# A change to a kernel

A Trainium2 kernel in raw Bass. Each change is traced through the code before it is run; then its result is given, and at the end why.

## The inputs

From the reference program:

~~~python
kernel_name = 'mk_xattn_seq_d2_seqx_r4_44d6f7'
~~~

The reference program's inputs, by name, type and shape:

~~~text
x: float32 [2, 512, 320]
ctx_768: float32 [2, 1024, 192]
L0_xattn_Wq: float32 [320, 320]
L0_xattn_Wk: float32 [192, 320]
L0_xattn_Wv: float32 [192, 320]
L0_xattn_Wq_ca: float32 [4, 320]
L0_xattn_Wk_ca: float32 [192, 320]
L0_xattn_Wv_ca: float32 [192, 320]
L0_xattn_Wout: float32 [320, 320]
L0_xattn_b_out: float32 [320]
L1_xattn_n1_g: float32 [320]
L1_xattn_n1_b: float32 [320]
L1_xattn_q1: float32 [320, 320]
L1_xattn_k1: float32 [320, 320]
L1_xattn_v1: float32 [320, 320]
L1_xattn_o1_w: float32 [320, 320]
L1_xattn_o1_b: float32 [320]
L1_xattn_n2_g: float32 [320]
L1_xattn_n2_b: float32 [320]
L1_xattn_q2: float32 [320, 320]
L1_xattn_k2: float32 [192, 320]
L1_xattn_v2: float32 [192, 320]
L1_xattn_o2_w: float32 [320, 320]
L1_xattn_o2_b: float32 [320]
L1_xattn_n3_g: float32 [320]
L1_xattn_n3_b: float32 [320]
L1_xattn_ff_w1: float32 [320, 2560]
L1_xattn_ff_b1: float32 [2560]
L1_xattn_ff_w2: float32 [1280, 320]
L1_xattn_ff_b2: float32 [320]
~~~

## The kernel

This version passes the check below. Parts that the changes do not touch are left out, as marked.

~~~python
import numpy as np
import concourse.bass as bass
from concourse import mybir
F32 = mybir.dt.float32
F32R = mybir.dt.float32r
ALU = mybir.AluOpType
ACT = mybir.ActivationFunctionType
AX = mybir.AxisListType
B, SQ, D = 2, 512, 320
SK, DC = 1024, 192
TOK = B * SQ
TT = TOK // 128
FTILES = [(0, 128), (128, 128), (256, 64)]
KF = len(FTILES)
CT, CP = 2, 96
NCA = 4
UQ = DC
H0, D0 = 8, 40
H1, D1 = 20, 16
# ... lines 20 to 24 left out
SLOTS = 4
SBANKS = (4, 5, 6)
W0, W1 = D0 + 2, D1 + 1
V0, V1 = H0 * W0 + 64 - W0, H1 * W1 + 32 - W1
OBANK = 7
class Attention:
    def __init__(self, name, heads, d, width, stack, nq, qt, keys, lead):
        self.name, self.heads, self.d = name, heads, d
        self.width = width
        self.g = 128 // width
        self.pairs = self.g // 2
        self.groups = B * heads // self.g
        self.stack, self.inner = stack, self.g // stack
        self.rows = 3 * d
        self.nq, self.qt, self.nqt = nq, qt, nq // qt
        self.keys = keys
        self.row = SK if keys > SQ else SQ
        self.kt = -(-keys // 128)
        self.size = [min(128, keys - 128 * t) for t in range(self.kt)]
        self.chunks = [(c, min(512, keys - c)) for c in range(0, keys, 512)]
        self.items = [(stack * i + e, q, c) for i in range(self.inner) for q in range(self.nqt)
                      for c in range(len(self.chunks)) for e in range(stack)]
        self.per_step = len(self.items) // self.kt
        self.lead = lead
        self.cols = self.g * self.nqt
        self.scale = float(d) ** -0.5
        assert len(self.items) % self.kt == 0
    def base(self, j):
        return 64 * (j % self.stack)
    def column(self, j, q):
# ... lines 55 to 61 stand in the diff
        self.a, self.n, self.number = a, n, number
        self.turn = number % SLOTS
class Stream:
    def __init__(self, name, attentions, number):
        self.name = name
        self.groups = []
        for a in attentions:
            for n in range(a.groups):
                self.groups.append(Group(a, n, number + len(self.groups)))
        self.steps = [(i, t) for i, g in enumerate(self.groups) for t in range(g.a.kt)]
        self.first_step, self.first_pair, pairs, k = {}, {}, 0, 0
        self.item_use, self.flip_use = {}, {}
        for s, (i, t) in enumerate(self.steps):
# ... lines 75 to 84 left out
        self.lead = self.groups[0].a.lead
    def pairs_to(self, i):
        return self.first_pair[i] + self.groups[i].a.kt * self.groups[i].a.pairs
    def chunks_at(self, s):
        reach = [s0 + self.groups[i].a.lead for s0, (i, t) in enumerate(self.steps[:s + 1])]
        before = max([self.lead - 1] + reach[:-1])
# ... lines 91 to 98 left out
S_FIRST = Stream("first", (A_MAIN, A_CA), 0)
S_SELF = Stream("self", (A_SELF,), 16)
S_CROSS = Stream("cross", (A_CROSS,), 26)
def build(nc, ins, out_dram):
    at = [16512]
    def place(name, shape, dt=F32, offset=None):
        size = int(np.prod(shape[1:])) * 4
        if offset is None:
            offset = at[0]
            at[0] += -(-size // 32) * 32
        return nc.alloc_sbuf_tensor_at(name, shape, dt, offset=offset)
    def region(size):
        start = at[0]
        at[0] += size
        return start
    ident = place("ident", [128, 128])
# ... lines 115 to 120 stand in the diff
    w_s2 = place("w_s2", [128, KF, D])
    w_pad_b = place("w_pad_b", [128, 5, D])
    w_pad_a = place("w_pad_a", [128, 5, D])
    act_high = place("act_high", [128, KF, TOK], F32R, offset=first_weight)
    act_low = place("act_low", [128, KF, TOK], F32R, offset=at[0])
# ... lines 126 to 141 stand in the diff
    probs = place("probs", [128, PRING, 2, SQ], F32, offset=r2 + 49152)
# ... lines 143 to 150 stand in the diff
    w2_raw = place("w2_raw", [128, FT, D], F32, offset=r1)
    w1_low = place("w1_low", [128, KF, 2 * FF], F32R, offset=r2)
    w1_high = place("w1_high", [128, KF, 2 * FF], F32R, offset=r2 + 30720)
    ff_low = place("ff_low", [128, FT, SQ], F32R, offset=r2 + 61440)
    ff_high = place("ff_high", [128, FT, SQ], F32R, offset=r2 + 81920)
    w2_low = place("w2_low", [128, FT, D], F32R, offset=r1)
    w2_high = place("w2_high", [128, FT, D], F32R, offset=r1 + 12800)
    gelu = place("gelu", [128, 2, SQ], F32, offset=r1 + 25600)
    split = place("split", [128, RING, 2, SQ], F32R, offset=r2 + 49152)
    ep3 = place("ep3", [32, B, SQ], offset=r2 + 65536)
    maxp = place("maxp", [128, SLOTS, 32])
    negm = place("negm", [128, SLOTS, 16])
    msplit = place("msplit", [16, SLOTS, 2, 128], F32R)
    r5 = region(2048)
    turned = place("turned", [128, SQ], offset=r5)
    recip = place("recip", [128, 32])
    ca_nat = place("ca_nat", [NCA, B, DC], offset=r5)
    r6 = region(3072)
    xhat = place("xhat", [128, 2, 384], offset=r6)
    wqca = place("wqca", [NCA, D], offset=r6)
    q2t = place("q2t", [128, KF, UQ], offset=r6)
    stats = place("stats", [128, 6])
    mv = place("mv", [128, TT, 2])
    rstd = place("rstd", [128, TT])
    std = place("std", [128, TT])
# ... lines 176 to 184 stand in the diff
        return nc.dram_tensor(name, shape, F32, kind="Internal").ap()
    q0_d, x0_d = dram("q0_d", [2, B * D, SQ]), dram("x0_d", [2, B * D, SQ])
    k0_d, cq_d = dram("k0_d", [2, B * D, SK]), dram("cq_d", [2, B * D, UQ])
    q1_d, k1_d = dram("q1_d", [2, B * D, SQ]), dram("k1_d", [2, B * D, SQ])
    q2_d, k2_d = dram("q2_d", [2, B * D, SQ]), dram("k2_d", [2, B * D, SK])
    count = [0]
    def sem(name):
        count[0] += 1
        return nc.alloc_semaphore(name)
    loads = {
        "a": [(act_t[:, :, 0:SQ], ins["x_t"][:, :, 0:SQ]), (w_s0[:], ins["Wq"])],
# ... lines 196 to 207 stand in the diff
    def rows_of(dst, b, m, c, n):
        f0, fn = FTILES[m]
        return dst[:, b * D + f0:b * D + f0 + fn, c:c + n].rearrange("t f n -> f t n")
    def feat_job(w, parts, ktiles, src, m, b, c, n, dst):
        f0, fn = FTILES[m]
        return dict(kind="s", mm=[(w[0:p, k, f0:f0 + fn], src(k, p)) for k, p in zip(range(ktiles), parts)],
                    m=fn, n=n, src=None, dst=rows_of(dst, b, m, c, n))
    XP = [128, 128, 64]
    CPS = [CP, CP]
    def x_cols(b):
        return lambda k, p: act_t[0:p, k, b * SQ:(b + 1) * SQ]
    def c_cols(b, c):
        return lambda k, p: ctx_t[0:p, k, b * SK + c:b * SK + c + 512]
    def v_job(mm, layer, dst, tile):
        return dict(kind="v", mm=mm, layer=layer, src=None, dst=dst[:, tile, :])
    C_FROM = KF
    def q0_jobs(b):
        return [feat_job(w_s0, XP, KF, x_cols(b), m, b, 0, SQ, q0_d) for m in range(KF)]
    def key_jobs(w, dst, b):
        return [feat_job(w, CPS, CT, c_cols(b, c), m, b, c, 512, dst) for c in (0, 512) for m in range(KF)]
    def value_jobs(w, layer, dst, b):
        return [v_job([(ctx_t[0:CP, k, b * SK + t * 128:b * SK + t * 128 + 128], w[0:CP, k, :]) for k in range(CT)],
                      layer, dst, b * 8 + t) for t in range(8)]
# ... lines 231 to 244 stand in the diff
            for m in range(KF):
# ... lines 246 to 260 stand in the diff
        def __init__(self, name, jobs, banks=(0, 1, 2, 3), vbanks=(4, 5)):
            self.banks, self.vbanks = banks, vbanks
            self.jobs, ns, nv, nm = [], 0, 0, 0
            for at_, j in enumerate(jobs):
                j["at"] = at_
                if j["kind"] == "s":
                    j["i"], ns = ns, ns + 1
                    if j["mm"]:
                        nm += 1
                        j["mm_count"] = nm
                else:
                    j["i"], nv = nv, nv + 1
                    if j["mm"]:
                        nm += 1
                        j["mm_count"] = nm
                self.jobs.append(j)
# ... lines 277 to 282 stand in the diff
        def wait_stored(self, eng):
            for s in range(RING):
                n = len(range(s, self.ns, RING))
                if n:
                    eng.wait_ge(self.stored[s], 16 * n)
# ... lines 288 to 295 stand in the diff
        return ph.jobs[x * n // of:(x + 1) * n // of]
    def split_bank(ph, j):
        return PS[0:j["m"], ph.banks[j["i"] % len(ph.banks)], 0:j["n"]]
    def value_bank(ph, j):
        return PS[:, ph.vbanks[j["i"] % 2], 0:D]
# ... lines 301 to 305 left out
    def pe_projection(pe, ph, jobs=None):
        nb = len(ph.banks)
        for j in ph.jobs if jobs is None else jobs:
            inputs_in(pe, ph, j)
            if not j["mm"]:
                continue
            if j["kind"] == "s":
                if j["i"] >= nb:
                    pe.wait_ge(ph.low, j["i"] - nb + 1)
# ... lines 315 to 319 left out
            for k, (w, a) in enumerate(j["mm"]):
                mm = nc.tensor.matmul(o, w, a, start=(k == 0), stop=(k == len(j["mm"]) - 1))
            mm.then_inc(ph.product, 1)
    def heads_of(v, heads, w):
        return v[:, 0:heads * w].rearrange("p (h w) -> p h w", w=w)
    def act_projection(act, ph):
        for j in ph.jobs:
            inputs_in(act, ph, j)
            if j["mm"]:
                act.wait_ge(ph.product, j["mm_count"])
            i = j["i"]
            if j["kind"] == "s":
                if i >= RING:
                    act.wait_ge(ph.stored[i % RING], 16 * (i // RING))
                nc.scalar.copy(split[0:j["m"], i % RING, 0, 0:j["n"]],
                               split_bank(ph, j) if j["mm"] else j["src"]).then_inc(ph.high, 1)
            else:
                s = value_bank(ph, j)
                if j["layer"] == 0:
                    v, o = s.rearrange("p (h d) -> p h d", d=D0), heads_of(j["dst"], H0, W0)
                    nc.scalar.copy(o[:, :, 1:32], v[:, :, 0:31])
                    nc.scalar.copy(o[:, :, 33:42], v[:, :, 31:40]).then_inc(ph.padded, 1)
                else:
                    nc.scalar.copy(heads_of(j["dst"], H1, W1)[:, :, 1:W1],
                                   s.rearrange("p (h d) -> p h d", d=D1)).then_inc(ph.padded, 1)
    def dve_projection(dve, ph, jobs=None):
        for j in ph.jobs if jobs is None else jobs:
            if j["kind"] == "s":
                i = j["i"]
                dve.wait_ge(ph.high, i + 1)
                nc.vector.tensor_tensor(split[0:j["m"], i % RING, 1, 0:j["n"]],
                                        split_bank(ph, j) if j["mm"] else j["src"],
                                        split[0:j["m"], i % RING, 0, 0:j["n"]].bitcast(F32),
                                        ALU.subtract).then_inc(ph.low, 1)
    def sp_projection(sp, ph, jobs=None):
        for j in ph.jobs if jobs is None else jobs:
            i = j["i"]
            if j["kind"] == "s":
# ... lines 358 to 366 stand in the diff
        n = st.name
        st.score = sem(f"{n}_score")
        st.score_free = sem(f"{n}_score_free")
        st.neg_ready = sem(f"{n}_neg_ready")
        st.m_high = sem(f"{n}_m_high")
        st.pair = sem(f"{n}_pair")
        st.exp = sem(f"{n}_exp")
        st.used = sem(f"{n}_used")
        st.out_read = sem(f"{n}_out_read")
# ... lines 376 to 383 stand in the diff
            if g.a is A_CA:
                g.place = g.n
                g.q_t = q_sl[g.n // 2][:, 512 * (g.n % 2):512 * (g.n % 2) + 512]
                g.k_t = k_sl[g.n // 2][:, 1024 * (g.n % 2):1024 * (g.n % 2) + 1024]
            else:
                s = g.number % SLOTS
# ... lines 390 to 393 left out
            g.loads, g.m_loads = brought[g.place], m_brought[g.turn]
# ... lines 395 to 400 left out
    def sp_load_q(sp, g):
        a = g.a
        for e in range(a.stack):
            r0 = (g.n * a.stack + e) * a.d * a.inner
            both = a.qd[:, r0:r0 + a.d * a.inner, :].rearrange("s (d i) n -> s d (i n)", i=a.inner)
# ... lines 406 to 409 left out
    def sp_load_k(sp, g):
        a = g.a
        for e in range(a.stack):
            r0 = (g.n * a.stack + e) * a.d * a.inner
            both = a.kd[:, r0:r0 + a.d * a.inner, :].rearrange("s (d i) n -> s d (i n)", i=a.inner)
# ... lines 415 to 418 left out
    def sp_load_m(sp, st, i):
# ... lines 420 to 423 left out
        for e in range(a.stack):
            for part in range(2):
                f = a.base(e) + a.rows + part
                sp.dma_start(g.q_t[f:f + 1, 0:cols * a.qt].bitcast(F32).rearrange("o (c n) -> o c n", n=a.qt),
                             msplit[e * cols:(e + 1) * cols, g.turn, part, 0:a.qt].bitcast(F32)).then_inc(
                    m_loaded[g.turn], 16)
    def sp_load(sp, st, i):
        sp_load_k(sp, st.groups[i])
        sp_load_q(sp, st.groups[i])
    def sp_first(sp):
# ... lines 434 to 451 stand in the diff
            if i == nm - 1:
                sp_load_m(sp, st, nm + 1)
            sp.wait_ge(st.pair, st.pairs_to(i))
            if i + SLOTS < nm:
                sp_load(sp, st, i + SLOTS)
            else:
                c = nm + 2 * (i + SLOTS - nm)
                sp_load(sp, st, c)
                sp_load(sp, st, c + 1)
        for i in range(nm + 2, len(st.groups)):
            sp_load_m(sp, st, i)
    def sp_self(sp):
# ... lines 464 to 476 stand in the diff
                sp.wait_ge(st.pair, st.pairs_to(i))
# ... lines 478 to 484 stand in the diff
        sp_projection(sp, crossp)
# ... lines 486 to 497 stand in the diff
                sp.wait_ge(st.pair, st.pairs_to(i))
                sp_load(sp, st, i + SLOTS)
    def pe_attention(pe, st, side=None):
        pe.sem_inc(st.used, PRING)
        def item(i, m):
# ... lines 503 to 506 left out
            if m == 0:
                pe.wait_ge(q_loaded[g.place], g.loads)
# ... lines 509 to 511 left out
            nc.tensor.matmul(PS[0:a.qt, SBANKS[k % 3], 0:cn],
# ... lines 513 to 515 left out
        def flip(i):
# ... lines 517 to 521 left out
            nc.tensor.transpose(PS[0:a.cols, SBANKS[k % 3], 0:a.qt], negm[0:a.qt, g.turn, 0:a.cols],
                                ident[0:a.qt, 0:a.qt]).then_inc(st.score, 1)
        def maxima(chunks, part=0, of=1):
            for c in chunks:
                ended, items = st.chunk(c)
                for i, m in items[part * len(items) // of:(part + 1) * len(items) // of]:
# ... lines 528 to 530 left out
        def scores(i, t, p):
# ... lines 532 to 538 left out
            for half in range(2):
                j = 2 * p + half
                f = a.base(j)
                mm = nc.tensor.matmul(PS[0:sz, 2 * (x % 2) + half, 0:a.nq],
                                      k_view(g)[f:f + a.rows + 2, j // a.stack, t * 128:t * 128 + sz],
                                      q_view(g)[f:f + a.rows + 2, j // a.stack, :], start=True, stop=True)
            mm.then_inc(st.pair, 1)
        def values(i, t, p):
# ... lines 547 to 549 left out
            if t == 0 and p == 0:
                pe.wait_ge(st.out_read, i + 1)
                if a is A_CA and g.n == 0:
# ... lines 553 to 555 left out
            per = a.groups // B
            tile = g.n // per * (a.row // 128) + t
            for half in range(2):
                j = 2 * p + half
                h = g.n % per * a.g + j
                mm = nc.tensor.matmul(PS[w * j:w * j + w, OBANK, 0:a.nq],
                                      a.vc[0:sz, tile, a.vw * h:a.vw * h + w],
                                      probs[0:sz, x % PRING, half, 0:a.nq],
                                      start=(t == 0), stop=(t == a.kt - 1), tile_position=(0, w * j))
            mm.then_inc(st.used, 1)
        for x in range(st.lead):
            maxima([x])
# ... lines 568 to 574 stand in the diff
            for p in range(st.groups[0].a.pairs):
                scores(*st.steps[s], p)
        if one:
            for s in range(0, len(st.steps), 2):
                for u in (s, s + 1):
# ... lines 580 to 592 left out
    def act_attention(act, st):
        act.sem_inc(st.exp, 2)
        x = 0
        for i, t in st.steps:
            a = st.groups[i].a
            for p in range(a.pairs):
                act.wait_ge(st.pair, x + 1)
                act.wait_ge(st.used, x + 1)
                nc.scalar.activation(probs[0:a.size[t], x % PRING, :, 0:a.nq],
                                     PS[0:a.size[t], 2 * (x % 2):2 * (x % 2) + 2, 0:a.nq],
                                     ACT.Exp, scale=a.scale).then_inc(st.exp, 1)
                x += 1
    def dve_attention(dve, st, side=None):
# ... lines 606 to 624 left out
        def halve(i):
# ... lines 626 to 629 left out
            src = PS[0:a.cols, SBANKS[k % 3], 0:a.qt]
            nc.vector.tensor_copy(msplit[0:a.cols, g.turn, 0, 0:a.qt], src).then_inc(st.m_high, 1)
# ... lines 632 to 649 left out
        def normalise(i, part):
# ... lines 651 to 654 left out
            if part == 0:
# ... lines 656 to 659 left out
                nc.vector.transpose(turned[:, 0:a.nq], PS[:, OBANK, 0:a.nq]).then_inc(st.out_read, 1)
# ... lines 661 to 667 left out
            elif part == 3:
                dve.wait_ge(st.norm, 2 * i + 2)
                nc.vector.transpose(a.dest[:, g.n, 0:a.nq], turned[:, 0:a.nq]).then_inc(a.out_done, 1)
# ... lines 671 to 676 left out
        for part in range(4):
            normalise(len(st.groups) - 1, part)
    x_blank, x_filled = sem("x_blank"), sem("x_filled")
    def pool_blank(v, heads, w, ones):
        nc.gpsimd.memset(v[:, :, heads * w:], 0.0)
        for c in ones:
            o = nc.gpsimd.memset(v[:, :, 0:heads * w].rearrange("p t (h w) -> p t h w", w=w)[:, :, :, c:c + 1], 1.0)
        return o
    def pool_x_values(pool):
        pool.wait_ge(second.low, second.ns)
        pool_blank(vxc, H0, W0, (0, 32)).then_inc(x_blank, 1)
        pool.wait_ge(x_blank, 1)
        pool.wait_ge(loaded_x, 16)
# ... lines 690 to 694 left out
    def pool_rows_first(pool):
        for s in range(SLOTS):
            m = nc.gpsimd.memset(k_sl[s][96:128, :].bitcast(F32), 1.0)
        m.then_inc(first_ones, 1)
        pool.wait_ge(first_ones, 1)
    def pool_rows_stacked(pool):
        st = S_FIRST
        pool.wait_ge(st.used, PRING + st.all_pairs)
        pool_blank(v1c, H1, W1, (0,)).then_inc(v1_set, 1)
        pool.wait_ge(v1_set, 1)
# ... lines 705 to 707 left out
        m.then_inc(stack_ones, 1)
        pool.wait_ge(stack_ones, 1)
    ca_prod, ca_evac = sem("ca_prod"), sem("ca_evac")
    ca_chain = sem("ca_chain")
    ca_ready = sem("ca_ready")
    def pe_ca_weights(pe):
        pe.wait_ge(first.low, first.ns)
        for i, w in enumerate((w_kca, w_vca)):
            for m, (f0, fn) in enumerate(FTILES):
                for k in range(CT):
                    both = ctx_t[0:CP, k, :].rearrange("p (b s) -> p b s", b=B)[:, :, SK - NCA:SK]
                    mm = nc.tensor.matmul(PS[0:fn, i, 8 * m:8 * m + 8], w[0:CP, k, f0:f0 + fn], both,
                                          start=(k == 0), stop=(k == CT - 1))
            mm.then_inc(ca_prod, 1)
        pe.wait_ge(ca_evac, 4)
        for b in range(B):
            for m, (f0, fn) in enumerate(FTILES):
                mm = nc.tensor.matmul(PS[0:32, 2 + b, 0:D], vbd[0:fn, b, m, :, :].rearrange("p h t -> p (h t)"),
                                      w_s1[0:fn, m, :], start=(m == 0), stop=(m == KF - 1))
            mm.then_inc(ca_prod, 1)
    def dve_ca_weights(dve):
# ... lines 729 to 737 left out
        for b in range(B):
            dve.wait_ge(ca_prod, 2 + b + 1)
            nc.vector.tensor_copy(vw[:, b, :], PS[0:32, 2 + b, 0:D]).then_inc(ca_evac, 1)
    def pe_ca_tail(pe):
        for b in range(B):
            pe.wait_ge(A_CA.out_done, A_CA.groups)
            if b:
                pe.wait_ge(ca_ready, 5 * b)
            for m, (f0, fn) in enumerate(FTILES):
                for g in range(4):
                    mm = nc.tensor.matmul(PS[0:fn, m, 0:UQ], w_pad_b[:, g, f0:f0 + fn], ca_t[:, b * 4 + g, :],
                                          start=(g == 0), stop=(g == 3))
                mm.then_inc(ca_prod, 1)
            pe.wait_ge(ca_ready, 5 * b + 3)
            for h in range(2):
                for m, (f0, fn) in enumerate(FTILES):
                    mm = nc.tensor.matmul(PS[0:CP, 3, 32 * h:32 * h + 32], q2t[0:fn, m, 96 * h:96 * h + 96],
                                          kbd[0:fn, b, m, :, :].rearrange("p h t -> p (h t)"),
                                          start=(m == 0), stop=(m == KF - 1))
            mm.then_inc(ca_prod, 1)
            pe.wait_ge(ca_evac, 6 + 2 * b + 2)
            for h in range(2):
                mm = nc.tensor.matmul(PS[0:32, 4, 0:SQ], p3[:, b, h, :], onehot[:, h, :],
                                      start=(h == 0), stop=(h == 1))
            mm.then_inc(ca_prod, 1)
    def act_ca_tail(act):
        for b in range(B):
            for m, (f0, fn) in enumerate(FTILES):
                act.wait_ge(ca_prod, 4 + 5 * b + m + 1)
                nc.scalar.copy(q2t[0:fn, m, :], PS[0:fn, m, 0:UQ]).then_inc(ca_ready, 1)
            act.wait_ge(ca_evac, 6 + 2 * b + 1)
            nc.scalar.activation(p3[:, b, :, :], s3[:, :, :], ACT.Exp, scale=A_CA.scale).then_inc(ca_ready, 1)
            act.wait_ge(ca_prod, 4 + 5 * b + 5)
            nc.scalar.copy(ep3[:, b, :], PS[0:32, 4, 0:SQ]).then_inc(ca_ready, 1)
    def dve_ca_tail(dve):
        for b in range(B):
# ... lines 774 to 784 left out
            nc.vector.tensor_reduce(recip[0:CP, 16:32], e, AX.X, ALU.add).then_inc(ca_chain, 1)
            dve.wait_ge(ca_chain, 3 * b + 2)
            nc.vector.reciprocal(recip[0:CP, 0:16], recip[0:CP, 16:32]).then_inc(ca_chain, 1)
            dve.wait_ge(ca_chain, 3 * b + 3)
            nc.vector.tensor_tensor(e, e, recip[0:CP, 0:16].rearrange("p (g o) -> p g o", o=1)
                                    .to_broadcast([CP, 16, NCA]), ALU.mult).then_inc(ca_evac, 1)
    class Join:
        def __init__(self, groups, w, bias, norm, ca):
            self.groups, self.w, self.bias, self.norm, self.ca = groups, w, bias, norm, ca
            self.doubled = norm == 2
            self.ftiles = [(0, 128), (128, 128), (256, 128)] if self.doubled else FTILES
            self.base = norm * TT
            self.end = self.base + TT
        biased = sem("join_biased")
        product = sem("join_product")
        added = sem("join_added")
        chain = sem("join_chain")
        root = sem("join_root")
        normed = sem("join_normed")
        flipped = sem("join_flipped")
        ready = sem("join_ready")
    join0 = Join(4, w_pad_a, 0, 0, True)
    join1 = Join(5, w_pad_b, 1, 1, False)
    join2 = Join(5, w_pad_a, 2, 2, False)
    def pool_bias(pool, jn):
        for t in range(TT):
            o = nc.gpsimd.tensor_tensor(resid[:, t, :], resid[:, t, :], brows[:, jn.bias, :], ALU.add)
        o.then_inc(jn.biased, 1)
    def pe_join(pe, jn, a):
        pe.wait_ge(a.out_done, a.groups)
        if jn.ca:
            pe.wait_ge(ca_ready, 10)
        def product(t):
            b, c = t // 4, (t % 4) * 128
# ... lines 819 to 825 stand in the diff
            mm.then_inc(jn.product, 1)
        def flip(t):
            pe.wait_ge(jn.normed, jn.base + t + 1)
            if t >= 4:
                pe.wait_ge(jn.ready, jn.base + t - 3)
            for m, (f0, fn) in enumerate(jn.ftiles):
                mm = nc.tensor.transpose(PS[0:fn, 4 + t % 4, 128 * m:128 * m + 128], xhat[:, t % 2, f0:f0 + fn],
                                         ident[:, :])
            mm.then_inc(jn.flipped, 1)
        for t in range(TT + 2):
            if t < TT:
                product(t)
            if t >= 2:
                flip(t - 2)
    def dve_join(dve, jn):
        dve.wait_ge(jn.biased, jn.norm + 1)
        for t in range(TT):
            dve.wait_ge(jn.product, jn.base + t + 1)
            nc.vector.tensor_tensor(resid[:, t, :], PS[:, t % 4, 0:D], resid[:, t, :], ALU.add).then_inc(jn.added, 1)
            dve.wait_ge(jn.added, jn.base + t + 1)
            nc.vector.bn_stats(stats[:, :], resid[:, t, :]).then_inc(jn.chain, 1)
            dve.wait_ge(jn.chain, 3 * (jn.base + t) + 1)
            nc.vector.bn_aggr(mv[:, t, :], stats[:, :]).then_inc(jn.chain, 1)
            dve.wait_ge(jn.chain, 3 * (jn.base + t) + 2)
            dve.wait_ge(jn.root, jn.base + t + 1)
            nc.vector.reciprocal(rstd[:, t:t + 1], std[:, t:t + 1]).then_inc(jn.chain, 1)
            dve.wait_ge(jn.chain, 3 * (jn.base + t) + 3)
            if t >= 2:
                dve.wait_ge(jn.flipped, jn.base + t - 1)
# ... lines 855 to 857 left out
            nc.vector.tensor_scalar(xhat[:, t % 2, 0:D], resid[:, t, :], mv[:, t, 0:1], rstd[:, t:t + 1],
                                    ALU.subtract, ALU.mult).then_inc(jn.normed, 1)
    def act_join(act, jn):
        def flipped(t):
            act.wait_ge(jn.flipped, jn.base + t + 1)
# ... lines 863 to 867 left out
            o.then_inc(jn.ready, 1)
        for t in range(TT + 1):
            if t < TT:
                act.wait_ge(jn.chain, 3 * (jn.base + t) + 2)
                nc.scalar.activation(std[:, t:t + 1], mv[:, t, 1:2], ACT.Sqrt, bias=eps[:, :]).then_inc(jn.root, 1)
            if t:
                flipped(t - 1)
    w1_loaded, w2_loaded = sem("w1_loaded"), sem("w2_loaded")
    ff_product, ff_gelu, ff_inner = sem("ff_product"), sem("ff_gelu"), sem("ff_inner")
    split_high, split_low = sem("split_high"), sem("split_low")
    ff_biased, ff_down, ff_out, out_stored = sem("ff_biased"), sem("ff_down"), sem("ff_out"), sem("out_stored")
# ... lines 879 to 903 left out
    def act_split(act, kind, x):
        raw, high, low = ff_parts(kind, x)
# ... lines 906 to 911 left out
        if kind == "act":
            act.wait_ge(join2.ready, join2.end)
# ... lines 914 to 916 left out
    def dve_split(dve, kind, x):
        raw, high, low = ff_parts(kind, x)
        dve.wait_ge(split_high, is_split(kind, x))
        nc.vector.tensor_tensor(low, raw, high.bitcast(F32), ALU.subtract).then_inc(split_low, 1)
# ... lines 921 to 923 left out
    def pe_ff(pe):
        def up(i):
# ... lines 926 to 933 left out
            for part in range(2):
                f0 = part * FF + m * 128
                for n, (w, k, a) in enumerate(UP_TERMS):
                    mm = nc.tensor.matmul(PS[:, 2 * (i % 2) + part, :], w[:, k, f0:f0 + 128], a[:, k, cols],
                                          start=(n == 0), stop=(n == len(UP_TERMS) - 1))
            mm.then_inc(ff_product, 1)
        def down(t):
# ... lines 941 to 945 left out
            for m in range(FT):
                for n, (a, w) in enumerate(((ff_high, w2_high), (ff_high, w2_low), (ff_low, w2_high))):
                    mm = nc.tensor.matmul(PS[:, 4 + t % 4, 0:D], a[:, m, rows], w[:, m, :],
                                          start=(m == 0 and n == 0), stop=(m == FT - 1 and n == 2))
            mm.then_inc(ff_down, 1)
# ... lines 951 to 959 left out
        for part in BEFORE:
# ... lines 961 to 971 left out
    def dve_ff(dve):
        def result(t):
            dve.wait_ge(ff_down, t + 1)
            nc.vector.tensor_tensor(resid[:, t, :], PS[:, 4 + t % 4, 0:D], resid[:, t, :], ALU.add).then_inc(ff_out, 1)
        for part in BEFORE:
            dve_split(dve, *part)
        for i in range(B * FT):
# ... lines 979 to 984 left out
            nc.vector.scalar_tensor_tensor(out=ff_raw[:, m, :], in0=PS[:, 2 * (i % 2), :],
                                           scalar=params[:, 18 + m:19 + m], in1=gelu[:, i % 2, :],
                                           op0=ALU.add, op1=ALU.mult).then_inc(ff_inner, 1)
            for part in after_inner(i):
                dve_split(dve, *part)
# ... lines 990 to 992 left out
    pads_set = sem("pads_set")
    block = nc.Block()
    with block:
        @block.sync
        def _(sp):
            for dst, part in loads["a"]:
                sp.dma_start(dst, part).then_inc(loaded_a, 16)
            for dst, part in loads["c"]:
                sp.dma_start(dst, part).then_inc(loaded_c, 16)
            for dst, part in loads["d"]:
                sp.dma_start(dst, part).then_inc(loaded_d, 16)
            sp_projection(sp, first)
# ... lines 1005 to 1017 stand in the diff
            sp.dma_start(w1_raw[:], ins["ff_w1"]).then_inc(w1_loaded, 16)
            sp.wait_ge(join2.product, join2.end)
            sp.dma_start(w2_raw[:], ins["ff_w2"]).then_inc(w2_loaded, 16)
            for t in range(TT):
                sp.wait_ge(ff_out, t + 1)
                sp.dma_start(out_dram[t * 128:(t + 1) * 128, :], resid[:, t, :]).then_inc(out_stored, 16)
            sp.wait_ge(out_stored, 16 * TT)
        @block.tensor
        def _(pe):
            pe.wait_ge(loaded_a, ALL_A)
            pe_projection(pe, first)
            pe.wait_ge(loaded_d, ALL_D)
            pe_ca_weights(pe)
            pe.wait_ge(ca_evac, 6)
            pe.wait_ge(first.padded, first.nv)
            pe_attention(pe, S_FIRST, side=second)
            pe.wait_ge(S_FIRST.out_read, 1 + len(S_FIRST.groups))
# ... lines 1035 to 1051 stand in the diff
        def _(act):
            act.wait_ge(loaded_a, ALL_A)
            act.wait_ge(pads_set, 1)
            act_projection(act, first)
            first.wait_stored(act)
            act_projection(act, second)
            second.wait_stored(act)
            act_attention(act, S_FIRST)
            act.wait_ge(loaded_b, ALL_B)
# ... lines 1061 to 1077 stand in the diff
        @block.vector
        def _(dve):
            dve.wait_ge(loaded_a, ALL_A)
            dve_projection(dve, first)
            dve.wait_ge(loaded_d, ALL_D)
            dve_ca_weights(dve)
            dve_attention(dve, S_FIRST, side=second)
# ... lines 1085 to 1100 stand in the diff
            pool.wait_ge(loaded_b, ALL_B)
            pool_bias(pool, join0)
# ... lines 1103 to 1111 stand in the diff
            for t in range(TT):
                o = nc.gpsimd.tensor_tensor(resid[:, t, :], resid[:, t, :], brows[:, 3, :], ALU.add)
            o.then_inc(ff_biased, 1)
def kernel(**inputs):
    import numpy as _np
# ... lines 1117 to 1164 left out
        "q2": tiles(i[L1 + "q2"][:, by1]), "k2": tiles(i[L1 + "k2"][:, by1], CP), "v2": tiles(i[L1 + "v2"], CP),
# ... lines 1166 to 1181 left out
~~~

## The check

Each version is built for the chip and then run in the instruction-level simulator with its race detector on. The run must end, and the outputs must be finite and agree with the reference within bounds. A version can fail by a data race, a semaphore race, a deadlock, NaN or inf, wrong values, a read of memory that it has not written, or a refusal by the build. The simulator fills memory that was never written with NaN and refuses most reads of bytes that still belong to an earlier tile.

## Change 1, to the kernel above

~~~diff
--- before.py
+++ after.py
@@ -55,7 +55,7 @@
         return (j % self.stack * self.inner + j // self.stack) * self.nqt + q
 A_MAIN = Attention("main", H0, D0, 64, 1, SQ, 128, SK - NCA, 13)
 A_CA = Attention("ca", H0, D0, 64, 1, UQ, 96, SQ, 10)
-A_SELF = Attention("self", H1, D1, 32, 2, SQ, 128, SQ, 7)
+A_SELF = Attention("self", H1, D1, 32, 2, SQ, 128, SQ, 8)
 A_CROSS = Attention("cross", H1, D1, 32, 2, SQ, 128, SK, 12)
 class Group:
     def __init__(self, a, n, number):
@@ -115,6 +115,7 @@
     params = place("params", [128, 38])
     brows = place("brows", [128, 4, D])
     onehot = place("onehot", [CP, 2, SQ])
+    hmask = place("hmask", [128, KF, H0 * NCA])
     first_weight = at[0]
     w_s0 = place("w_s0", [128, KF, D])
     w_s1 = place("w_s1", [128, KF, D])
@@ -126,16 +127,16 @@
     at_act = at[0]
     act_t = place("act_t", [128, KF, TOK])
     resid = place("resid", [128, TT, D])
-    r1 = region(32768)
+    r1 = region(max(16384 + 4 * 2560 + 2 * 2560, 20480 + 6144))
     ctx_t = place("ctx_t", [CP, CT, B * SK], offset=r1)
     w_k0 = place("w_k0", [CP, CT, D], offset=r1 + 16384)
     w_v0 = place("w_v0", [CP, CT, D], offset=r1 + 18944)
-    w_k2 = place("w_k2", [CP, CT, D], offset=r1 + 22528)
-    w_v2 = place("w_v2", [CP, CT, D], offset=r1 + 25088)
-    w_kca = place("w_kca", [CP, CT, D], offset=r1 + 27648)
-    w_vca = place("w_vca", [CP, CT, D], offset=r1 + 30208)
-    hmask = place("hmask", [128, KF, H0 * NCA], offset=r1 + 21504)
-    ca_t = place("ca_t", [128, 8, UQ], offset=r1 + 16384)
+    w_k2 = place("w_k2", [CP, CT, D], offset=r1 + 21504)
+    w_v2 = place("w_v2", [CP, CT, D], offset=r1 + 24064)
+    w_kca = place("w_kca", [CP, CT, D], offset=r1 + 26624)
+    w_vca = place("w_vca", [CP, CT, D], offset=r1 + 29184)
+    out_t = place("out_t", [128, 10, SQ], offset=r1)
+    ca_t = place("ca_t", [128, 8, UQ], offset=r1 + 20480)
     r2 = region(SLOTS * 12288 + PRING * 4096 + 22912 + 22720)
     q_sl = [place(f"q_sl{s}", [128, 1024], F32R, offset=r2 + 12288 * s) for s in range(SLOTS)]
     k_sl = [place(f"k_sl{s}", [128, 2048], F32R, offset=r2 + 12288 * s + 4096) for s in range(SLOTS)]
@@ -143,8 +144,6 @@
     v0c = place("v0c", [128, 2 * 8, V0], offset=r2 + 65536)
     v2c = place("v2c", [128, 2 * 8, V1], offset=r2 + 88448)
     v1c = place("v1c", [128, 2 * 4, V1], offset=r2 + 65536 + 11456)
-    out_a = place("out_a", [128, 10, SQ], offset=r2 + 88448)
-    out_b = place("out_b", [128, 10, SQ], offset=r2 + 65536)
     vxc = place("vxc", [128, 2 * 4, V0], offset=at_act)
     w1_raw = place("w1_raw", [128, KF, 2 * FF], F32, offset=r2)
     ff_raw = place("ff_raw", [128, FT, SQ], F32, offset=r2 + 61440)
@@ -176,9 +175,9 @@
     eps = place("eps", [128, 1])
     kbd = place("kbd", [128, B, KF, H0, NCA])
     vbd = place("vbd", [128, B, KF, H0, NCA])
-    vw = place("vw", [32, B, D], offset=r1 + 27648)
-    p3 = place("p3", [CP, B, 2, 32], offset=r1 + 30208)
-    s3 = place("s3", [CP, 2, 32], offset=r1 + 30720)
+    vw = place("vw", [32, B, D], offset=r1 + 26624)
+    p3 = place("p3", [CP, B, 2, 32], offset=r1 + 29184)
+    s3 = place("s3", [CP, 2, 32], offset=r1 + 29696)
     assert at[0] <= 229344, at[0]
     PS = nc.alloc_psum_tensor("PS", [128, 8, 512], F32)
     def dram(name, shape):
@@ -196,12 +195,13 @@
         "c": [(ctx_t[:, :, 0:SK], ins["ctx_t"][:, :, 0:SK]), (w_k0[:], ins["Wk"]), (w_v0[:], ins["Wv"])],
         "d": [(act_t[:, :, SQ:TOK], ins["x_t"][:, :, SQ:TOK]), (ctx_t[:, :, SK:B * SK], ins["ctx_t"][:, :, SK:B * SK]),
               (wqca[:], ins["Wq_ca"]), (ca_nat[:], ins["ca"]), (w_kca[:], ins["Wk_ca"]), (w_vca[:], ins["Wv_ca"]),
-              (w_s1[:], ins["Wout"]), (hmask[:], ins["hmask"]), (ident[:], ins["ident"])],
+              (w_s1[:], ins["Wout"]), (hmask[:], ins["hmask"]), (ident[:], ins["ident"]),
+              (w_k2[:], ins["k2"]), (w_v2[:], ins["v2"])],
         "b": [(onehot[:], ins["onehot"]), (params[:], ins["params"]), (w_pad_b[:], ins["Wq_g"]),
               (w_pad_a[:], ins["Wout_g"]), (brows[:].rearrange("p a d -> p (a d)"), ins["brows"].partition_broadcast(128)),
-              (w_s2[:], ins["v1"]), (w_k2[:], ins["k2"]), (w_v2[:], ins["v2"])],
+              (w_s2[:], ins["v1"])],
     }
-    loaded_x = sem("loaded_x")
+    loaded_x, loaded_w = sem("loaded_x"), sem("loaded_w")
     loaded_a, loaded_b = sem("loaded_a"), sem("loaded_b")
     loaded_c, loaded_d = sem("loaded_c"), sem("loaded_d")
     ALL_A, ALL_B, ALL_C, ALL_D = (16 * len(loads[n]) for n in "abcd")
@@ -231,14 +231,20 @@
     def first_jobs():
         return q0_jobs(0) + key_jobs(w_k0, k0_d, 0) + value_jobs(w_v0, 0, v0c, 0)
     def second_jobs():
-        jobs = q0_jobs(1) + key_jobs(w_k0, k0_d, 1)
+        split_jobs = q0_jobs(1) + key_jobs(w_k0, k0_d, 1)
         for b in range(B):
-            jobs += [dict(kind="s", mm=None, m=FTILES[m][1], n=SQ, src=x_cols(b)(m, FTILES[m][1]),
-                          dst=rows_of(x0_d, b, m, 0, SQ)) for m in range(KF)]
+            split_jobs += [dict(kind="s", mm=None, m=FTILES[m][1], n=SQ, src=x_cols(b)(m, FTILES[m][1]),
+                                dst=rows_of(x0_d, b, m, 0, SQ)) for m in range(KF)]
         for b in range(B):
-            jobs += [dict(kind="s", mm=[(wqca[:, FTILES[m][0]:FTILES[m][0] + FTILES[m][1]], ca_nat[:, b, :])],
-                          m=FTILES[m][1], n=UQ, src=None, dst=rows_of(cq_d, b, m, 0, UQ)) for m in range(KF)]
-        return jobs + value_jobs(w_v0, 0, v0c, 1)
+            split_jobs += [dict(kind="s", mm=[(wqca[:, FTILES[m][0]:FTILES[m][0] + FTILES[m][1]], ca_nat[:, b, :])],
+                                m=FTILES[m][1], n=UQ, src=None, dst=rows_of(cq_d, b, m, 0, UQ)) for m in range(KF)]
+        split_jobs += key_jobs(w_k2, k2_d, 0) + key_jobs(w_k2, k2_d, 1)
+        whole_jobs = value_jobs(w_v0, 0, v0c, 1) + value_jobs(w_v2, 1, v2c, 0) + value_jobs(w_v2, 1, v2c, 1)
+        jobs = []
+        for i, j in enumerate(split_jobs):
+            jobs.append(j)
+            jobs += whole_jobs[i * len(whole_jobs) // len(split_jobs):(i + 1) * len(whole_jobs) // len(split_jobs)]
+        return jobs
     def self_jobs():
         jobs = []
         for b in range(B):
@@ -246,15 +252,13 @@
                 jobs.append(feat_job(w_s0, XP, KF, x_cols(b), m, b, 0, SQ, q1_d))
                 jobs.append(feat_job(w_s1, XP, KF, x_cols(b), m, b, 0, SQ, k1_d))
         return jobs
-    def self_side_jobs():
+    def self_value_jobs():
         jobs = []
         for b in range(B):
             for t in range(4):
                 jobs.append(v_job([(act_t[0:p, k, (b * 4 + t) * 128:(b * 4 + t + 1) * 128], w_s2[0:p, k, :])
                                    for k, p in enumerate(XP)], 1, v1c, b * 4 + t))
-        return jobs + key_jobs(w_k2, k2_d, 0)
-    def cross_side_jobs():
-        return key_jobs(w_k2, k2_d, 1) + value_jobs(w_v2, 1, v2c, 0) + value_jobs(w_v2, 1, v2c, 1)
+        return jobs
     def cross_jobs():
         return [feat_job(w_s0, XP, KF, x_cols(b), m, b, 0, SQ, q2_d) for b in range(B) for m in range(KF)]
     class Projection:
@@ -277,6 +281,8 @@
             self.ns, self.nv = ns, nv
             self.product = sem(name + "_product")
             self.padded = sem(name + "_padded") if nv else None
+            if not ns:
+                return
             self.high = sem(name + "_high")
             self.low = sem(name + "_low")
             self.stored = [sem(f"{name}_stored{s}") for s in range(RING)]
@@ -288,8 +294,7 @@
     first = Projection("first", first_jobs())
     second = Projection("second", second_jobs(), (0, 1, 2), (3, OBANK))
     selfp = Projection("selfp", self_jobs())
-    selfv = Projection("selfv", self_side_jobs(), (0, 1, 2), (3, OBANK))
-    crossv = Projection("crossv", cross_side_jobs(), (0, 1, 2), (3, OBANK))
+    selfv = Projection("selfv", self_value_jobs(), (), (3, OBANK))
     crossp = Projection("crossp", cross_jobs())
     def share(ph, x, of):
         n = len(ph.jobs)
@@ -358,9 +363,9 @@
                 sp.wait_ge(ph.low, i + 1)
                 sp.dma_start(j["dst"], split[0:j["m"], i % RING, :, 0:j["n"]].bitcast(F32)).then_inc(
                     ph.stored[i % RING], 16)
-    for a, (qd, kd, vc, vw_, dest) in ((A_MAIN, (q0_d, k0_d, v0c, W0, out_a)), (A_CA, (cq_d, x0_d, vxc, W0, ca_t)),
-                                       (A_SELF, (q1_d, k1_d, v1c, W1, out_a)),
-                                       (A_CROSS, (q2_d, k2_d, v2c, W1, out_b))):
+    for a, (qd, kd, vc, vw_, dest) in ((A_MAIN, (q0_d, k0_d, v0c, W0, out_t)), (A_CA, (cq_d, x0_d, vxc, W0, ca_t)),
+                                       (A_SELF, (q1_d, k1_d, v1c, W1, out_t)),
+                                       (A_CROSS, (q2_d, k2_d, v2c, W1, out_t))):
         a.qd, a.kd, a.vc, a.vw, a.dest = qd, kd, vc, vw_, dest
         a.out_done = sem(f"{a.name}_out_done")
     for st in (S_FIRST, S_SELF, S_CROSS):
@@ -376,8 +381,7 @@
         st.norm = sem(f"{n}_norm")
     q_loaded = [sem(f"q_loaded{s}") for s in range(2 * SLOTS)]
     m_loaded = [sem(f"m_loaded{s}") for s in range(SLOTS)]
-    first_ones, stack_ones = sem("first_ones"), sem("stack_ones")
-    v1_set, v2_set = sem("v1_set"), sem("v2_set")
+    first_ones, stack_ones, v1_set = sem("first_ones"), sem("stack_ones"), sem("v1_set")
     brought, m_brought = [0] * (2 * SLOTS), [0] * SLOTS
     for st in (S_FIRST, S_SELF, S_CROSS):
         for g in st.groups:
@@ -434,18 +438,18 @@
         st = S_FIRST
         first.wait_stored(sp)
         sp.wait_ge(first_ones, 1)
-        for i in range(SLOTS):
-            sp_load(sp, st, i)
-        sp.dma_start(resid[:], ins["x"]).then_inc(loaded_x, 16)
+        sp_load(sp, st, 0)
         for x in range(A_MAIN.kt + 1):
             sp_projection(sp, second, share(second, x, st.lead))
-            if x < len(loads["b"]):
-                dst, part = loads["b"][x]
-                sp.dma_start(dst, part).then_inc(loaded_b, 16)
+            if x in (0, 4, 8):
+                sp_load(sp, st, 1 + x // 4)
         sp_load_m(sp, st, 0)
         for x in range(A_MAIN.kt + 1, st.lead):
             sp_projection(sp, second, share(second, x, st.lead))
         second.wait_stored(sp)
+        sp.dma_start(resid[:], ins["x"]).then_inc(loaded_x, 16)
+        for dst, part in loads["b"]:
+            sp.dma_start(dst, part).then_inc(loaded_b, 16)
         nm = A_MAIN.groups
         for i in range(nm):
             sp_load_m(sp, st, i + 1)
@@ -464,13 +468,10 @@
         st = S_SELF
         selfp.wait_stored(sp)
         sp.wait_ge(stack_ones, 1)
-        for i in range(SLOTS):
+        for i in range(SLOTS - 1):
             sp_load(sp, st, i)
-        for x in range(A_SELF.kt + 1):
-            sp_projection(sp, selfv, share(selfv, x, st.lead))
         sp_load_m(sp, st, 0)
-        for x in range(A_SELF.kt + 1, st.lead):
-            sp_projection(sp, selfv, share(selfv, x, st.lead))
+        sp_load(sp, st, SLOTS - 1)
         for i in range(len(st.groups) - 1):
             sp_load_m(sp, st, i + 1)
             if i + SLOTS < len(st.groups):
@@ -478,7 +479,6 @@
                 sp_load(sp, st, i + SLOTS)
     def sp_cross(sp):
         st, before = S_CROSS, S_SELF
-        selfv.wait_stored(sp)
         for i in range(SLOTS):
             sp.wait_ge(before.pair, before.pairs_to(len(before.groups) - SLOTS + i))
             sp_load_k(sp, st.groups[i])
@@ -486,12 +486,7 @@
         crossp.wait_stored(sp)
         for i in range(SLOTS):
             sp_load_q(sp, st.groups[i])
-        for x in range(A_CROSS.kt + 1):
-            sp_projection(sp, crossv, share(crossv, x, st.lead))
         sp_load_m(sp, st, 0)
-        for x in range(A_CROSS.kt + 1, st.lead):
-            sp_projection(sp, crossv, share(crossv, x, st.lead))
-        crossv.wait_stored(sp)
         for i in range(len(st.groups) - 1):
             sp_load_m(sp, st, i + 1)
             if i + SLOTS < len(st.groups):
@@ -568,7 +563,8 @@
             if side is not None:
                 pe_projection(pe, side, share(side, x, st.lead))
         if side is not None:
-            pe.wait_ge(side.low, side.ns)
+            if side.ns:
+                pe.wait_ge(side.low, side.ns)
             pe.wait_ge(side.padded, side.nv)
         one = st.groups[0].a.pairs == 1
         for s in range(2 if one else 1):
@@ -819,7 +815,7 @@
             if t >= 4:
                 pe.wait_ge(jn.added, jn.base + t - 3)
             for g in range(jn.groups):
-                mm = nc.tensor.matmul(PS[:, t % 4, 0:D], a.dest[:, b * jn.groups + g, c:c + 128], jn.w[:, g, :],
+                mm = nc.tensor.matmul(PS[:, t % 4, 0:D], out_t[:, b * jn.groups + g, c:c + 128], jn.w[:, g, :],
                                       start=(g == 0), stop=(g == jn.groups - 1 and not jn.ca))
             if jn.ca:
                 mm = nc.tensor.matmul(PS[:, t % 4, 0:D], ep3[:, b, c:c + 128], vw[:, b, :], start=False, stop=True)
@@ -1005,13 +1001,13 @@
             sp_first(sp)
             sp.wait_ge(ca_evac, 6)
             for dst, name in ((w_s0, "q1"), (w_s1, "k1")):
-                sp.dma_start(dst[:], ins[name]).then_inc(loaded_b, 16)
+                sp.dma_start(dst[:], ins[name]).then_inc(loaded_w, 16)
             sp.wait_ge(ca_prod, 4 + 10)
-            sp.dma_start(w_pad_b[:], ins["o1_g"]).then_inc(loaded_b, 16)
+            sp.dma_start(w_pad_b[:], ins["o1_g"]).then_inc(loaded_w, 16)
             sp.wait_ge(join0.product, join0.end)
-            sp.dma_start(w_pad_a[:], ins["o2_g"]).then_inc(loaded_b, 16)
+            sp.dma_start(w_pad_a[:], ins["o2_g"]).then_inc(loaded_w, 16)
             sp_projection(sp, selfp)
-            sp.dma_start(w_s0[:], ins["q2"]).then_inc(loaded_b, 16)
+            sp.dma_start(w_s0[:], ins["q2"]).then_inc(loaded_w, 16)
             sp_self(sp)
             sp_cross(sp)
             sp.wait_ge(A_CROSS.out_done, A_CROSS.groups)
@@ -1035,17 +1031,17 @@
             pe.wait_ge(loaded_b, ALL_B)
             pe_ca_tail(pe)
             pe_join(pe, join0, A_MAIN)
-            pe.wait_ge(loaded_b, ALL_B + 16 * 4)
+            pe.wait_ge(loaded_w, 16 * 4)
             pe.wait_ge(join0.ready, join0.end)
             pe_projection(pe, selfp)
             pe.wait_ge(selfp.low, selfp.ns)
             pe_attention(pe, S_SELF, side=selfv)
             pe_join(pe, join1, A_SELF)
-            pe.wait_ge(loaded_b, ALL_B + 16 * 5)
+            pe.wait_ge(loaded_w, 16 * 5)
             pe.wait_ge(join1.ready, join1.end)
             pe_projection(pe, crossp)
             pe.wait_ge(crossp.low, crossp.ns)
-            pe_attention(pe, S_CROSS, side=crossv)
+            pe_attention(pe, S_CROSS)
             pe_join(pe, join2, A_CROSS)
             pe_ff(pe)
         @block.scalar
@@ -1061,17 +1057,11 @@
             act_ca_tail(act)
             act_join(act, join0)
             act_projection(act, selfp)
-            selfp.wait_stored(act)
             act.wait_ge(v1_set, 1)
             act_projection(act, selfv)
-            selfv.wait_stored(act)
             act_attention(act, S_SELF)
             act_join(act, join1)
             act_projection(act, crossp)
-            crossp.wait_stored(act)
-            act.wait_ge(v2_set, 1)
-            act_projection(act, crossv)
-            crossv.wait_stored(act)
             act_attention(act, S_CROSS)
             act_join(act, join2)
             act_ff(act)
@@ -1085,16 +1075,17 @@
             dve_ca_tail(dve)
             dve_join(dve, join0)
             dve_projection(dve, selfp)
-            dve_attention(dve, S_SELF, side=selfv)
+            dve_attention(dve, S_SELF)
             dve_join(dve, join1)
             dve_projection(dve, crossp)
-            dve_attention(dve, S_CROSS, side=crossv)
+            dve_attention(dve, S_CROSS)
             dve_join(dve, join2)
             dve_ff(dve)
         @block.gpsimd
         def _(pool):
             nc.gpsimd.memset(eps[:], EPS)
-            pool_blank(v0c, H0, W0, (0, 32)).then_inc(pads_set, 1)
+            pool_blank(v0c, H0, W0, (0, 32))
+            pool_blank(v2c, H1, W1, (0,)).then_inc(pads_set, 1)
             pool.wait_ge(pads_set, 1)
             pool_rows_first(pool)
             pool_x_values(pool)
@@ -1103,9 +1094,6 @@
             pool_rows_stacked(pool)
             pool.wait_ge(join0.normed, join0.end)
             pool_bias(pool, join1)
-            pool.wait_ge(join1.product, join1.end)
-            pool_blank(v2c, H1, W1, (0,)).then_inc(v2_set, 1)
-            pool.wait_ge(v2_set, 1)
             pool.wait_ge(join1.normed, join1.end)
             pool_bias(pool, join2)
             pool.wait_ge(join2.normed, join2.end)
~~~

### Trace

1. Hunks in order.
- A_SELF lead 7→8.
- `hmask` gets its own 384 bytes. r1 shrinks to 31744. `w_k2`, `w_v2`, `w_kca`, `w_vca`, `vw`, `p3`, `s3` and `ca_t` move. `out_t` at r1 replaces `out_a`/`out_b`.
- `w_k2`/`w_v2` loads move from list b to list d. New semaphore `loaded_w`.
- `second_jobs` gains the cross keys and values, interleaved. The self side keeps values only. `crossv` goes. `Projection` returns early with ns = 0.
- All dests except CA become `out_t`. `v2_set` goes.
- `sp_first`, `sp_self`, `sp_cross` are reordered, with waits removed.
- PE guards `side.ns`. The join reads `out_t`. ACT loses `wait_stored` calls. Pool blanks `v2c` at the start.

2. Space in r1. `ctx_t` is 2·2048·4 = 16384; `w_k0` runs to 18944, `w_v0` to 21504, `w_k2` to 24064, `w_v2` to 26624, `w_kca` to 29184, `w_vca` to 31744. The region is max(31744, 26624) = 31744. `out_t` is 10·512·4 = 20480, and `ca_t` covers 20480–26624. `vw` covers 26624–29184, `p3` 29184–29696, `s3` 29696–29952. Later, `gelu` ends at 25600+4096 = 29696, inside. The total falls by 1024 − 384 = 640 bytes, so the assert that held still holds.

3. Does `out_t` overwrite `ctx_t` or `w_k0` while a projection reads them? All users of `ctx_t` are now in `first`, `pe_ca_weights` and `second`. PE ends its lead with `pe.wait_ge(side.low, side.ns)` and `pe.wait_ge(side.padded, side.nv)`, before any value matmul. DVE normalises a group only from OBANK results of those later matmuls. `ca_t` over `w_v0`, `w_k2` and `w_v2` is ordered by the same waits. The list loads into r1 are all in lists c and d, and PE passed `loaded_d` before the side work; list b no longer writes r1.

4. One `out_t` for three layers: could A_SELF overwrite columns join0 still reads? PE runs join0 before S_SELF. S_SELF outputs need S_SELF matmuls, and the Trainium skill's TensorE page has matmuls complete in program order, so the join0 reads precede. The same holds for join1 and A_CROSS. `w2_raw` on r1 follows `sp.wait_ge(join2.product, join2.end)`.

5. `second_jobs` counts: split 3+6+6+6+12 = 33, whole 8+8+8 = 24. The slice at i=0 is 0:0, at i=16 it is 11:12, at i=32 it is 23:24; all 24 are emitted. Total 57 over 13 shares: share 0 is jobs 0–3, share 12 is jobs 52–56. Split banks 0–2 are guarded by `pe.wait_ge(ph.low, j["i"] - nb + 1)`. The value-bank wait is in left-out lines 315–319. Banks 3 and 7 do not meet SBANKS 4–6, and `ca_evac` 6 precedes them for bank 3.

6. Does ACT read `act_t`'s second half before it lands? Its mm-less x jobs come after q0(1) jobs, whose `ph.product` follows PE's `loaded_d` wait. That orders them.

7. `v2c` is filled during S_FIRST and read in S_CROSS. Its bytes r2+88448 to 111168 were shared with `out_a`, now gone. `v1c` ends at 88448, `probs` at 65536, `ep3` starts at 65536 and takes 4096; none reaches it. `ff_high` does, but only after attention. The two blanks share one `pads_set` on the last memset. Each Pool core takes its instructions in FIFO order and completion needs all eight, so both blanks are covered; ACT writes only columns 1 and up.

8. SP loads in `sp_first`: group 0 first, then x = 0, 4, 8 load groups 1, 2, 3. The loop goes to 8 because kt+1 = 9. These groups are batch 0, stored before by `first.wait_stored(sp)`. PE reaches group 1 at chunk 8, long after the x=0 issue. `sp_load_m(0)` keeps its place after share 8; its inner waits are left out. Shares are larger now, so can the four-or-so ring entries stall DVE before m(0) is made? The maxima of a chunk come before its side share on PE, and the matching DVE lines 671–676 are hidden; nothing visible puts m(0) behind a share SP has not served.

9. `resid` and list b now go out after `second.wait_stored(sp)`. Pool's `loaded_x` wait sits after `second.low`; PE needs `vxc` only for A_CA. SP does not wait on Pool there. No cycle. `vxc` overlays `act_t`, whose readers all precede `second.low` = 33.

10. `loaded_b`: six loads, ALL_B = 96, the whole total. `loaded_w`: q1, k1, o1_g, o2_g make 64; q2 makes 80. Can q2 meet the wait for 64? q2 is issued after `sp_projection(sp, selfp)`, whose `low` waits need PE past that wait. No alternate increment, and `w_s0` has been read by then.

11. ACT lost `selfp.wait_stored` and `crossp.wait_stored`, yet `probs` and `split` share r2+49152. Does Exp overwrite a slot a store DMA still reads? SP runs `selfp.wait_stored(sp)` before the self loads and `crossp.wait_stored(sp)` before `sp_load_q`. PE waits `q_loaded` at item 0, then signals `st.pair`, which ACT awaits. The chain closes it for both streams.

12. `sp_cross` lost `selfv.wait_stored`, which covered k2_d. k2_d is now stored by `second`, awaited in `sp_first`. `crossv`'s wait goes with its jobs.

13. `selfv` with ns = 0: `nb = 0` is used only for kind "s", and 8 jobs over 8 leads give one each. PE skips `side.low`; ACT touches only `product` and `padded`; no DVE or SP call uses it. DVE with `side=None` depends on hidden lines, though the default is declared.

14. Lead 8: 16 items, kt 4, per_step 4. The lead does groups 0 and 1. At s=0 chunk 8 is group 2, loaded up front; at s=4 chunk 12 is group 3, loaded after m(0), which needs only chunk 4. At s=8 group 4 needs pair(0), already issued. At s=32 chunk 40 is past the last group. At most three groups are live in four slots; no deadlock.

15. Nothing followed through to a fault. The riskiest accesses are Exp over `split` (closed by SP's `crossp.wait_stored(sp)` before `sp_load_q`) and `out_t` over `ctx_t` (closed by `side.padded`). What remains is the left-out DVE code. The forecast is a pass.

Verdict before the run: it passes the check (chance of passing: 86 in 100).

### Result

The version passed the check. It also gave the right result on a Trainium2 chip.

## Why change 1 passed

A near version failed with a semaphore race:

~~~text
SemaphoreRace: SP (I-356) increments semaphore 102:loaded_b from 96 to 112 and is not ordered after Pool (I-9486)'s wait for it >= 96, which can be met by SP (I-248) (incremented it to 16), SP (I-249) (incremented it to 32), SP (I-250) (incremented it to 48), SP (I-251) (incremented it to 64), SP (I-252) (incremented it to 80), SP (I-253) (incremented it to 96) and also by SP (I-249) (incremented it to 32), SP (I-250) (incremented it to 48), SP (I-251) (incremented it to 64), SP (I-252) (incremented it to 80), SP (I-253) (incremented it to 96) and this update: on hardware the wait may pass after either.
~~~

From that version to this one:

~~~diff
--- before.py
+++ after.py
@@ -202,5 +202,5 @@
               (w_s2[:], ins["v1"])],
     }
-    loaded_x = sem("loaded_x")
+    loaded_x, loaded_w = sem("loaded_x"), sem("loaded_w")
     loaded_a, loaded_b = sem("loaded_a"), sem("loaded_b")
     loaded_c, loaded_d = sem("loaded_c"), sem("loaded_d")
@@ -1002,11 +1002,11 @@
             sp.wait_ge(ca_evac, 6)
             for dst, name in ((w_s0, "q1"), (w_s1, "k1")):
-                sp.dma_start(dst[:], ins[name]).then_inc(loaded_b, 16)
+                sp.dma_start(dst[:], ins[name]).then_inc(loaded_w, 16)
             sp.wait_ge(ca_prod, 4 + 10)
-            sp.dma_start(w_pad_b[:], ins["o1_g"]).then_inc(loaded_b, 16)
+            sp.dma_start(w_pad_b[:], ins["o1_g"]).then_inc(loaded_w, 16)
             sp.wait_ge(join0.product, join0.end)
-            sp.dma_start(w_pad_a[:], ins["o2_g"]).then_inc(loaded_b, 16)
+            sp.dma_start(w_pad_a[:], ins["o2_g"]).then_inc(loaded_w, 16)
             sp_projection(sp, selfp)
-            sp.dma_start(w_s0[:], ins["q2"]).then_inc(loaded_b, 16)
+            sp.dma_start(w_s0[:], ins["q2"]).then_inc(loaded_w, 16)
             sp_self(sp)
             sp_cross(sp)
@@ -1032,5 +1032,5 @@
             pe_ca_tail(pe)
             pe_join(pe, join0, A_MAIN)
-            pe.wait_ge(loaded_b, ALL_B + 16 * 4)
+            pe.wait_ge(loaded_w, 16 * 4)
             pe.wait_ge(join0.ready, join0.end)
             pe_projection(pe, selfp)
@@ -1038,5 +1038,5 @@
             pe_attention(pe, S_SELF, side=selfv)
             pe_join(pe, join1, A_SELF)
-            pe.wait_ge(loaded_b, ALL_B + 16 * 5)
+            pe.wait_ge(loaded_w, 16 * 5)
             pe.wait_ge(join1.ready, join1.end)
             pe_projection(pe, crossp)
~~~

The place most likely to break is the count behind Pool's `pool.wait_ge(loaded_b, ALL_B)`. List b now holds six loads, so `ALL_B` is 6·16 = 96. `loaded_b` receives only those six increments, because q1, k1, o1_g, o2_g and q2 use `.then_inc(loaded_w, 16)`. A value of 96 therefore needs every list-b load.

The near version kept the five later loads on `loaded_b`. Its message names I-356 raising the semaphore from 96 to 112, likely the q1 load, while Pool I-9486 may still be waiting for 96. The five loads I-249 to I-253 plus this one also make 96, without I-248. Between list b and q1, no printed SP wait depends on Pool having passed its wait; `sp.wait_ge(ca_evac, 6)` follows DVE's weight copies only.

The rule, from the message, is that an increment able to meet a wait must be ordered after it, or after the increments that the wait counts. The Trainium skill's DMA page agrees: DMAs in flight on one semaphore can fill each other's counts, and completion is not FIFO per issuing engine.

On `loaded_w`, the wait for 64 needs all four loads, and q2 follows the selfp stores, which PE feeds only after that wait.

The kernel before the change also added later loads to `loaded_b`; there list b went out in the share loop, ahead of `second.wait_stored(sp)`. The near version on a chip: not run.

The trace in hindsight. The forecast was right. Step 10 decided it: six loads make 96, "the whole total", and q2 cannot meet the wait for 64. It does not name Pool's wait, the one that raced in the near version.

Step 7 is false in "`v1c` ends at 88448": 65536 + 11456 + 8·355·4 = 88352. The end at 88448 is that of `v0c`, and the conclusion about `v2c` stands.

Steps 5, 8, 13 and 14 lean on left-out lines: the value-bank wait, the DVE order in the lead, DVE with no side, and the waits inside `sp_load_m`. The pass settles these doubts for the simulator, and the right chip result was reported separately.

To carry over. When loads are moved between lists or issued later, recount each DMA semaphore: where a later load adds to a semaphore that another engine awaits at a partial total, look for a line ordering that load after the wait or after the loads that the wait counts, or a separate semaphore.
